# A change to a kernel

A Trainium2 kernel in raw Bass. Each change is traced through the code before it is run; then its result is given, and at the end why.

## The inputs

From the reference program:

~~~python
kernel_name = 'mk_flamingo_gated_d1_seqx_r8_68a506'
~~~

The reference program's inputs, by name, type and shape:

~~~text
x: float32 [8, 128, 256]
ctx_2048: float32 [8, 128, 256]
mask_Bx1x2048_fk1: float32 [8, 1, 256]
g_xattn: float32 [1]
g_ffn: float32 [1]
L0_xattn_Wq: float32 [128, 128]
L0_xattn_bq: float32 [128]
L0_xattn_Wk: float32 [128, 128]
L0_xattn_bk: float32 [128]
L0_xattn_Wv: float32 [128, 128]
L0_xattn_bv: float32 [128]
L0_ffn_W1: float32 [1024, 256]
L0_ffn_W2: float32 [256, 1024]
~~~

## The kernel

This version passes the check below. Parts that the changes do not touch are left out, as marked.

~~~python
from contextlib import ExitStack
import concourse.bass as bass
from concourse import mybir
F32 = mybir.dt.float32
BF16 = mybir.dt.bfloat16
F16 = mybir.dt.float16
ALU = mybir.AluOpType
ACT = mybir.ActivationFunctionType
AX_X = mybir.AxisListType.X
HD = 8
NEG_HI = 999424.0
NEG_LO = 576.0
EPS = 1e-5
ROUND = 1536.0
# ... lines 15 to 21 left out
def gated_block(nc, x, ctx_in, mask, g_xattn, g_ffn, Wq, bq, Wk, bk, Wv, bv, W1, W2, out):
    B, C, T = x.shape
    H = C // HD
    U = H // 2
    FF = W1.shape[0]
    PAIRS = B // 2
    SLOTS = B * U
    AHEAD = 7
    FC = FF // 128
    DC = T // 128
    PROBS = 4
    VEC = 3
    WN = FF * T
    VH = 32
    V_LEN = 2 * DC * H * VH
# ... lines 37 to 40 left out
    PIECES = 4
    with ExitStack() as ctx:
        def sb(name, shape, dt):
            return ctx.enter_context(nc.sbuf_tensor(name, shape, dt))
# ... lines 45 to 49 left out
        ps_max = psum("ps_max", [128, VEC, 512], F32)
        ps_pv = psum("ps_pv", [128, 512], F32)
        x_sb = sb("x_sb", [128, B, T], F32)
        c_sb = sb("c_sb", [128, B, T], F32)
        xn = sb("xn", [128, 2 * T], F32)
        mask_b = sb("mask_b", [128, B, T], F32)
        mask_t = sb("mask_t", [128, B, DC], F32)
        mask_s = sb("mask_s", [128, B, DC], F32)
# ... lines 58 to 62 left out
        bv_b = sb("bv_b", [128, 128], F32)
        gates = sb("gates", [128, 2], F32)
        tg = sb("tg", [128, 2], F32)
# ... lines 66 to 77 left out
        v_aug = sb("v_aug", [128, 2, V_LEN + VH], F32)
# ... lines 79 to 81 left out
        stats = sb("stats", [128, 2, 6], F32)
        mv = sb("mv", [128, 2, 2], F32)
        rstd = sb("rstd", [128, 2], F32)
# ... lines 85 to 87 left out
        nmx = sb("nmx", [128, 2, DC, H], F32)
        nm_rest = sb("nm_rest", [128, DC, U], F32)
        nm3 = sb("nm3", [128, 2, DC, NM], BF16)
        negm = sb("negm", [NM, 2, T], BF16)
        rec = sb("rec", [128, 2 * DC, U], F32)
        attT = sb("attT", [128, T], F32)
        wsum = sb("wsum", [128, 2], F32)
        wmean = sb("wmean", [128, 2], F32)
# ... lines 96 to 105 stand in the diff
        minus_mean2 = sb("minus_mean2", [128, 1], F32)
        y = sb("y", [128, T], F32)
# ... lines 108 to 121 stand in the diff
            vec_full vec_out mix_out exp_full exp_done tanh_done
            nm_ready shift0_in shift_in pv_done pv_copied
            ln2_stats y_ready y_max y_scale yq_ready h_max h_scale hq_ready h_half h_half_out rstd2_ready stored
            w_sum w_tot w_scaled w_rounded w_quant w_copied silu_done dve pool""".split()
        S = {n: sem(n) for n in names}
        ld_c = [sem(f"ctx_in{b}") for b in range(B)]
# ... lines 128 to 147 stand in the diff
        def by_entry(table, late):
# ... lines 149 to 181 stand in the diff
        vec_order, vec_ends, exp_order = [], [], []
        for s in range(-AHEAD, LAST):
            if 0 <= s < SLOTS:
                exp_order.append(("exp", s))
            if s + AHEAD < SLOTS:
                vec_order += [("max", 2 * (s + AHEAD)), ("max", 2 * (s + AHEAD) + 1)]
                vec_ends += [("max", 2 * (s + AHEAD)), ("max", 2 * (s + AHEAD) + 1)]
# ... lines 189 to 192 left out
        vec_end = {u: n for n, u in enumerate(vec_ends)}
# ... lines 194 to 196 left out
        exp_bank = [ps_exp[:, n // 2, 512 * (n % 2):512 * (n % 2 + 1)] for n in range(4)]
# ... lines 198 to 212 left out
        def _(sp):
            sp.dma_start(x_sb[:, 0, :], x[0]).then_inc(S["ld_x0"], 16)
            sp.dma_start(wqkv[:, 1, :], Wk).then_inc(S["ld_wk"], 16)
            sp.dma_start(wqkv[:, 0, :], Wq).then_inc(S["ld_wq"], 16)
            def load_mask(b0, b1, done):
                sp.dma_start(mask_b[:, b0:b1, :].rearrange("p b t -> p (b t)"),
                             mask[b0:b1].rearrange("b o t -> o (b t)").to_broadcast([128, (b1 - b0) * T])).then_inc(done, 16)
            flat = mask.rearrange("b o t -> o (b t)")
            sp.dma_start(mrow[:, 0:2 * T], flat[:, 0:2 * T].to_broadcast([AUG, 2 * T])).then_inc(S["ld_mrow0"], 16)
            load_mask(0, 2, S["ld_mask0"])
            sp.dma_start(mflat[:], mask.rearrange("b o (c s) -> (b o c) s", s=128)).then_inc(S["ld_mflat"], 16)
            def aug_to_rows(p, cols, done):
                n = cols.stop - cols.start
                for o in (1, 0):
                    m = aug_m[:, o, p * 2 * T + cols.start:p * 2 * T + cols.stop].unsqueeze(1).to_broadcast([AUG, U, n])
                    sp.dma_start(rows[MASK_ROW::STEP, p % PLACES, :, o, cols], m).then_inc(done, 16)
                    c = aug_s[:, o, cols].unsqueeze(1).to_broadcast([AUG, U, n])
                    sp.dma_start(rows[SHIFT_ROW::STEP, p % PLACES, :, o, cols], c).then_inc(done, 16)
            def part_to_rows(queue, o, p, k, cols, done):
                for g, by in enumerate(SEGMENTS):
                    if by[o] == k:
                        queue.dma_start(rows[g::STEP, p % PLACES, :, o, cols], parts[:, o, k, cols]).then_inc(done, 16)
            first = slice(0, T)
            sp.wait_ge(S["first_hi"], 1)
            part_to_rows(sp, 1, 0, 0, first, S["entry0_rows"])
            sp.wait_ge(S["aug_set0"], 2)
            sp.wait_ge(S["dve_consts"], 2)
            aug_to_rows(0, first, S["entry0_rows"])
            sp.wait_ge(S["first_mid"], 1)
            part_to_rows(sp, 1, 0, 1, first, S["entry0_rows"])
            sp.wait_ge(S["first_low"], 1)
            part_to_rows(sp, 1, 0, 2, first, S["entry0_rows"])
# ... lines 245 to 250 stand in the diff
                k, o = n // 2, 1 - n % 2
                sp.wait_ge(S[("qk_hi", "qk_mid", "qk_low")[k]], 2 * p + 2 - o)
# ... lines 253 to 269 stand in the diff
                sp.dma_start(dst, negm[:, half, :]).then_inc(S["shift_in"], 16)
            for s in range(-AHEAD, LAST):
                for what, b in of_entry(PE_AT, s):
# ... lines 273 to 279 stand in the diff
                        sp.wait_ge(S["aug_set"], 2)
# ... lines 281 to 292 stand in the diff
                        sp.dma_start(out[b], x_sb[:, b, :]).then_inc(S["stored"], 16)
            sp.wait_ge(S["stored"], 16 * B)
        @block.gpsimd
        def _(pool):
            n = [0]
# ... lines 298 to 313 left out
            pool.wait_ge(S["ln_stats"], 1)
            inverse_std(mv[:, 0:1, 1], rstd[:, 0:1], minus_half[:, 0:1]).then_inc(S["rstd_ready"], 1)
            pool.wait_ge(S["ld_mrow0"], 16)
            pool.wait_ge(S["dve_consts"], 1)
            first = slice(0, T)
            second = slice(T, 2 * T)
            rest = slice(2 * T, B * T)
            def mask_rows(cols, done):
                nc.gpsimd.tensor_scalar(aug_m[:, 1, cols], mrow[:, cols], aug_by[:, 0:1], aug_by[:, 1:2],
                                        ALU.mult, ALU.add).then_inc(done, 1)
                nc.gpsimd.tensor_scalar(aug_m[:, 0, cols], mrow[:, cols], aug_by[:, 2:3], 0.0, ALU.mult, ALU.add).then_inc(done, 1)
            mask_rows(first, S["aug_set0"])
            pool.wait_ge(S["ln_stats"], 2)
            link(inverse_std(mv[:, 1:2, 1], rstd[:, 1:2], minus_half[:, 0:1]))
            link(nc.gpsimd.tensor_scalar(minus_mean[:, 1:2], mv[:, 1:2, 0], -1.0, 0.0, ALU.mult, ALU.add))
            nc.gpsimd.tensor_scalar(xn[:, T:2 * T], x_sb[:, 1, :], minus_mean[:, 1:2], rstd[:, 1:2],
                                    ALU.add, ALU.mult).then_inc(S["xn_ready"], 1)
            mask_rows(second, S["aug_set0"])
            def mask_qk(o, p):
# ... lines 333 to 340 stand in the diff
            def qk_rest(o, p):
                cols = pair_cols(p)
                pool.wait_ge(S["qk_hi"], 2 * p + 2 - o)
                nc.gpsimd.tensor_tensor(qk[:, o, cols], qk[:, o, cols], parts[:, o, 0, cols], ALU.subtract).then_inc(S["qk_rest"], 1)
# ... lines 345 to 359 left out
            pool.wait_ge(S["ld_mrow"], 16)
# ... lines 361 to 370 left out
            def pair_normalise(p):
                pool.wait_ge(S["ln_stats"], p + 2)
                if p == 1:
                    pool.wait_ge(S["second_q"], 1)
                    pool.wait_ge(S["first_q"], 1)
                else:
                    pool.wait_ge(S["exp_full"], exp_at[("q", p - 1)] + 1)
                link(inverse_std(mv[:, :, 1], rstd[:], minus_half[:]))
                link(nc.gpsimd.tensor_scalar(minus_mean[:], mv[:, :, 0], -1.0, 0.0, ALU.mult, ALU.add))
                for i in range(2):
                    ins = nc.gpsimd.tensor_scalar(xn[:, i * T:(i + 1) * T], x_sb[:, 2 * p + i, :], minus_mean[:, i:i + 1],
                                                  rstd[:, i:i + 1], ALU.add, ALU.mult)
# ... lines 383 to 389 stand in the diff
                nc.gpsimd.tensor_tensor(v, v, m.to_broadcast([128, 2 * DC, H, HD]), ALU.mult).then_inc(S["v_ready"], 1)
            def normalise_y(b):
                pool.wait_ge(S["ln2_stats"], b + 1)
                link(inverse_std(mv2[:, 1:2], rstd2[:], minus_half[:, 0:1]))
                link(nc.gpsimd.tensor_scalar(minus_mean2[:], mv2[:, 0:1], -1.0, 0.0, ALU.mult, ALU.add))
                nc.gpsimd.tensor_scalar(y[:], x_sb[:, b, :], minus_mean2[:], rstd2[:], ALU.add, ALU.mult).then_inc(S["y_ready"], 1)
            def quant_scale(at, floor, per):
                link(nc.gpsimd.tensor_scalar(at[1], at[0], floor, per, ALU.max, ALU.mult))
                link(nc.gpsimd.tensor_tensor(at[2], at[1], minus_one[:], ALU.pow))
            def quantise_y(b):
                at = [ys[:, b, i:i + 1] for i in range(4)]
                pool.wait_ge(S["y_max"], b + 1)
# ... lines 402 to 404 left out
                nc.gpsimd.tensor_scalar(yq[:], y[:], at[2], ROUND, ALU.mult, ALU.add).then_inc(S["yq_ready"], 1)
                pool.wait_ge(S["w_scaled"], 2)
                nc.gpsimd.tensor_scalar(at[3], at[1], half_mean[:], None, ALU.mult).then_inc(S["y_scale"], 1)
            def quantise_h(b):
                at = [hs[:, b, i:i + 1] for i in range(6)]
                step = ys[:, b, 3:4]
                pool.wait_ge(S["h_max"], 2 * b + 2)
                link(nc.gpsimd.tensor_scalar(at[0], at[0], at[5], step, ALU.max, ALU.mult))
                link(nc.gpsimd.tensor_scalar(at[1], at[0], 1e-5, None, ALU.max))
                link(nc.gpsimd.tensor_tensor(at[2], at[1], minus_one[:], ALU.pow))
# ... lines 415 to 426 stand in the diff
                    if what in ("mask_k", "mask_q"):
                        mask_qk("qk".index(what[-1]), i)
                    if what in ("rest_k", "rest_q"):
                        qk_rest("qk".index(what[-1]), i)
                    if what in ("low_k", "low_q"):
                        qk_low("qk".index(what[-1]), i)
                    if what == "v":
                        mask_v(i)
                    if what == "y" and i not in Y_ON_DVE:
                        normalise_y(i)
                    if what == "rstd":
                        pool.wait_ge(S["ln2_stats"], i + 1)
                        inverse_std(mv2[:, 1:2], rstd2[:], minus_half[:, 0:1]).then_inc(S["rstd2_ready"], 1)
# ... lines 440 to 446 left out
        def _(act):
            act.dma_start(c_sb[:, 0, :], ctx_in[0]).then_inc(ld_c[0], 16)
            for o, bvec in ((0, bq), (1, bk)):
                act.dma_start(bias_r[o:o + 1, :], bvec.rearrange("(o c) -> o c", o=1)).then_inc(S["ld_bias"], 16)
            act.dma_start(x_sb[:, 1, :], x[1]).then_inc(S["ld_x1"], 16)
            act.dma_start(c_sb[:, 1, :], ctx_in[1]).then_inc(ld_c[1], 16)
            act.dma_start(wqkv[:, 2, :], Wv).then_inc(S["ld_wv"], 16)
            for o, g in ((0, g_xattn), (1, g_ffn)):
                act.dma_start(gates[:, o:o + 1], g.rearrange("(o c) -> o c", o=1).to_broadcast([128, 1])).then_inc(S["ld_gates"], 16)
            act.dma_start(bv_b[:], bv.rearrange("(o c) -> o c", o=1).to_broadcast([128, 128])).then_inc(S["ld_bv"], 16)
            def first_part(o, k):
                act.wait_ge(S["first_rest" if k else "first_qk"], 2 - o)
                nc.scalar.activation(parts[:, o, k, 0:T], qk[:, o, 0:T], ACT.Copy).then_inc(S["first_mid" if k else "first_hi"], 1)
# ... lines 460 to 468 left out
            def add_bias(o, p):
                cols = pair_cols(p)
                if p == 0:
                    act.wait_ge(S["bias_ready"], 1)
                    act.wait_ge(S["second_q" if o == 0 else "second_k"], 1)
                    src = second_bank["qk"[o]]
                else:
# ... lines 476 to 478 left out
                    if p == 1:
                        act.wait_ge(S["first_low"], 2)
                    src = ps_exp[:, n % 2, 0:2 * T]
                nc.scalar.activation(qk[:, o, cols], src, ACT.Identity, bias=bias[:, o:o + 1]).then_inc(S["qk_evac"], 1)
# ... lines 483 to 500 left out
            act.wait_ge(S["ld_gates"], 32)
            nc.scalar.activation(tg[:], gates[:], ACT.Tanh).then_inc(S["tg_ready"], 1)
            def sum_weights(w):
                act.wait_ge(S["ld_w2"] if w else S["ld_w1"], 16 * PIECES)
                nc.scalar.activation(w_q[w][:], w_nat[w][:], ACT.Abs, accum_out=wsum[:, w:w + 1]).then_inc(S["w_sum"], 1)
            def round_weights(w):
                act.wait_ge(S["w_scaled"], 2)
                act.wait_ge(S["w_sum"], w + 1)
                nc.scalar.activation(w_q[w][:], w_nat[w][:], ACT.Copy, bias=ROUND,
                                     scale=wscale[:, w:w + 1]).then_inc(S["w_rounded"], 1)
            def copy_weights(w):
                n = exp_at[(("w_turn1", "w_turn2")[w], 0)]
                act.wait_ge(S["exp_full"], n + 1)
                for half in range(2):
                    src = ps_exp[:, n % 2, 512 * half:512 * (half + 1)].bitcast(F16)
                    if w == 0:
                        dst = w1T[:, :, :].rearrange("d k (c p) -> d c k p", c=FC)[:, 4 * half:4 * half + 4]
                        src = src.rearrange("d (c k p) -> d c k p", c=4, k=DC)
                    else:
# ... lines 520 to 525 stand in the diff
                elif b >= 1:
                    act.wait_ge(S["shift_in"], 16 * (2 * b - 2 + half))
                nc.scalar.activation(negm[:, half, :], ps_pv[0:NM, SHIFT_COL:SHIFT_COL + T // 2].bitcast(BF16),
                                     ACT.Copy).then_inc(S["shift_out"], 1)
                if b == 0 and half == 0:
                    act.wait_ge(S["shift_out"], 1)
                    act.dma_start(rows[SHIFT_ROW::2 * STEP, 0, 0:UQ, 0, 0:T], negm[:, 0, :]).then_inc(S["shift0_in"], 16)
            for s in range(-AHEAD, LAST):
# ... lines 534 to 542 left out
                if s % 4 == 1:
# ... lines 544 to 547 left out
                    for what, i in of_entry(PE_AT, s):
                        if what in ("shift0", "shift1"):
                            copy_shift(i, int(what[-1]))
                if s % 4 == 1 and 5 <= s < SLOTS + 2:
                    q = (s - 3) // 2
                    act.wait_ge(S["pv_done"], q + 1)
# ... lines 554 to 559 stand in the diff
                    if what in ("w_round1", "w_round2"):
                        round_weights(int(what[-1]) - 1)
                    if what in ("w_turn1", "w_turn2"):
                        copy_weights(int(what[-1]) - 1)
                    if what in ("k", "q"):
                        add_bias("qk".index(what), i)
                    if what in ("hi_k", "hi_q"):
                        cast_hi("qk".index(what[-1]), i)
                    if what in ("mid_k", "mid_q"):
                        cast_mid("qk".index(what[-1]), i)
                    if what == "y_turn":
                        act.wait_ge(S["y_turned"], i + 1)
                        if i >= 1:
                            act.wait_ge(S["vec_full"], vec_at[("up1", i - 1)] + 1)
                        nc.scalar.activation(yT[:], ps_pv[:, Y_COL:Y_COL + T // 2].bitcast(F16), ACT.Copy,
                                             bias=-ROUND).then_inc(S["y_out"], 1)
                    if what in ("up0", "up1"):
# ... lines 577 to 585 stand in the diff
                        if i >= 1:
                            act.wait_ge(S["vec_full"], vec_at[("down", i - 1)] + 1)
                        if i in H_ON_DVE:
                            act.wait_ge(S["h_half"], 1)
                            nc.scalar.activation(hT[:, 0:512], ps_exp[:, n % 2, 0:256].bitcast(F16), ACT.Copy,
                                                 bias=-ROUND).then_inc(S["h_half_out"], 1)
                            act.wait_ge(S["exp_full"], n + 1)
                            nc.scalar.activation(hT[:, 512:1024], ps_exp[:, n % 2, 512:768].bitcast(F16), ACT.Copy,
                                                 bias=-ROUND).then_inc(S["mix_out"], 1)
                        else:
                            act.wait_ge(S["exp_full"], n + 1)
                            nc.scalar.activation(hT[:], ps_exp[:, n % 2, 0:512].bitcast(F16), ACT.Copy,
                                                 bias=-ROUND).then_inc(S["mix_out"], 1)
        @block.vector
        def _(dve):
# ... lines 601 to 617 left out
            nc.vector.tensor_scalar(aug_by[:, 1:2], aug_by[:, 0:1], -1.0, None, ALU.mult).then_inc(S["dve_consts"], 1)
            link(nc.vector.memset(aug_s[:], 0.0))
            nc.vector.tensor_scalar(aug_s[:, 1, :], aug_s[:, 1, :], aug_by[:, 5:6], None, ALU.add).then_inc(S["dve_consts"], 1)
            dve.wait_ge(S["ld_x0"], 16)
            entry_stats(0, 0).then_inc(S["ln_stats"], 1)
            dve.wait_ge(S["ld_bias"], 32)
            nc.vector.tensor_copy(bias_p[:].rearrange("r (i d u) -> r i d u", i=2, u=U),
                                  bias_r[:].rearrange("r (u i d) -> r i d u", u=U, i=2)).then_inc(S["bias_row"], 1)
            def turn_projection(o):
                dve.wait_ge(S["turned_w"], (1, 0, 3)[o] + 1)
                src = turn_bank["qkv"[o]][:, 0:128]
                if o < 2:
                    src = src.rearrange("c (u i d) -> c i d u", u=U, i=2)
                    dst = wT[:, o, :].rearrange("c (i d u) -> c i d u", i=2, u=U)
                    nc.vector.tensor_scalar(dst, src, HD ** -0.5 if o == 0 else 1.0, None, ALU.mult).then_inc(S["w_turned"], 1)
                else:
                    nc.vector.tensor_copy(wT[:, 2, :], src).then_inc(S["w_turned"], 1)
            turn_projection(1)
            turn_projection(0)
            dve.wait_ge(S["rstd_ready"], 1)
            nc.vector.tensor_scalar(xn[:, 0:T], x_sb[:, 0, :], mv[:, 0, 0:1], rstd[:, 0:1],
                                    ALU.subtract, ALU.mult).then_inc(S["xn_ready"], 1)
            dve.wait_ge(S["turned_w"], 3)
            nc.vector.tensor_copy(bias[:, 1:2], turn_bank["bias"][:, 1:2])
            nc.vector.tensor_scalar(bias[:, 0:1], turn_bank["bias"][:, 0:1], HD ** -0.5, None, ALU.mult).then_inc(S["bias_ready"], 1)
            dve.wait_ge(S["bias_ready"], 1)
            dve.wait_ge(S["ld_mask0"], 16)
            def first_masked(o):
                dve.wait_ge(S["first_k" if o else "first_q"], 1)
                nc.vector.scalar_tensor_tensor(out=qk[:, o, 0:T], in0=first_bank["qk"[o]], scalar=bias[:, o:o + 1],
                                               in1=mask_b[:, 0, :], op0=ALU.add, op1=ALU.mult).then_inc(S["first_qk"], 1)
            def first_rest(o):
                dve.wait_ge(S["first_hi"], 2 - o)
                nc.vector.tensor_tensor(qk[:, o, 0:T], qk[:, o, 0:T], parts[:, o, 0, 0:T], ALU.subtract).then_inc(S["first_rest"], 1)
            def first_low(o):
                dve.wait_ge(S["first_mid"], 2 - o)
                nc.vector.tensor_tensor(parts[:, o, 2, 0:T], qk[:, o, 0:T], parts[:, o, 1, 0:T], ALU.subtract).then_inc(S["first_low"], 1)
# ... lines 655 to 657 left out
            dve.wait_ge(S["ld_x1"], 16)
# ... lines 659 to 661 left out
            nc.vector.bn_aggr(mv[:, 1, :], stats[:, 1, :]).then_inc(S["ln_stats"], 1)
            first_low(0)
            turn_projection(2)
            dve.wait_ge(S["mask_turned"], 1)
            nc.vector.tensor_copy(mask_t[:].rearrange("s b c -> s (b c)"), turn_bank["mask"][:, 0:B * DC]).then_inc(S["positions"], 1)
            for i in range(2):
                link(nc.vector.memset(v_aug[:, i], 0.0))
                ins = nc.vector.memset(v_aug[:, i, 16:16 + V_LEN].rearrange("s (n d) -> s n d", d=VH)[:, :, HD:HD + 1], 1.0)
                ins.then_inc(S["v_clear"], 1)
            def pair_stats(p):
                dve.wait_ge(S["ld_x2"] if p == 1 else S["ld_x_rest"], 16)
                dve.wait_ge(S["xn_ready"], p + 1)
# ... lines 674 to 695 stand in the diff
                dve.wait_ge(S["vec_full"], at + 1)
                nc.vector.tensor_reduce(nmx[:, b % 2, :, u // UQ * U + hh * UQ + u % UQ],
                                        ps_max[:, at % VEC, :].rearrange("t (c s) -> t c s", c=DC), AX_X,
                                        ALU.max, negate=True).then_inc(S["vec_out"], 1)
            def split_shift(b, half):
                dve.wait_ge(S["vec_out"], vec_end[("max", 2 * (U * b + UQ * (half + 1)) - 1)] + 1)
                dve.wait_ge(S["nm_clear"], 1)
                if b >= 1:
                    dve.wait_ge(S["shift_turned"], 2 * b - 1 + half)
                src = nmx[:, b % 2, :, U * half:U * (half + 1)].rearrange("t c (i u) -> t c i u", i=2)
                to = [nm3[:, half].rearrange("t c (i k u) -> t k c i u", i=2, k=SHIFTS)[:, k] for k in range(PARTS)]
# ... lines 707 to 711 left out
            def weight_scales():
                at = vec_at[("w_total", 0)]
                dve.wait_ge(S["vec_full"], at + 1)
                dve.wait_ge(S["tg_ready"], 1)
                nc.vector.tensor_scalar(wmean[:], ps_max[:, at % VEC, 0:2], 1.0 / float(WN), 1e-5, ALU.mult, ALU.max).then_inc(S["vec_out"], 1)
                dve.wait_ge(S["vec_out"], vec_end[("w_total", 0)] + 1)
# ... lines 718 to 720 left out
            def attention_out(b):
# ... lines 722 to 727 left out
                nc.vector.tensor_tensor(attT[:].rearrange("t (i h d) -> t i h d", i=2 * DC, h=U),
                                        o_ps[:, :, 0:U * HD].rearrange("t i (h d) -> t i h d", h=U),
                                        rec[:].unsqueeze(3).to_broadcast([128, 2 * DC, U, HD]),
                                        ALU.mult).then_inc(S["vec_out"], 1)
            def add_attention(b):
                at, end = vec_at[("back", b)], vec_end[("back", b)]
                dve.wait_ge(S["vec_full"], at + 1)
                nc.vector.tensor_tensor(x_sb[:, b, :], x_sb[:, b, :], ps_max[:, at % VEC, 0:T], ALU.add).then_inc(S["vec_out"], 1)
                dve.wait_ge(S["vec_out"], end + 1)
                if b >= 1:
                    dve.wait_ge(S["y_ready"], b)
                link(nc.vector.bn_stats(stats2[:], x_sb[:, b, :]))
                nc.vector.bn_aggr(mv2[:], stats2[:]).then_inc(S["ln2_stats"], 1)
            def y_max(b):
                dve.wait_ge(S["y_ready"], b + 1)
                nc.vector.tensor_reduce(ys[:, b, 0:1], y[:], AX_X, ALU.max, apply_absolute_value=True).then_inc(S["y_max"], 1)
            def normalise_y(b):
                dve.wait_ge(S["rstd2_ready"], Y_ON_DVE.index(b) + 1)
                nc.vector.tensor_scalar(y[:], x_sb[:, b, :], mv2[:, 0:1], rstd2[:], ALU.subtract, ALU.mult).then_inc(S["y_ready"], 1)
            def quantise_y(b):
                at = [ys[:, b, i:i + 1] for i in range(4)]
                dve.wait_ge(S["y_max"], b + 1)
# ... lines 750 to 752 left out
                nc.vector.tensor_scalar(yq[:], y[:], at[2], ROUND, ALU.mult, ALU.add).then_inc(S["yq_ready"], 1)
                nc.vector.tensor_scalar(at[3], at[1], half_mean[:], None, ALU.mult).then_inc(S["y_scale"], 1)
            def quantise_h(b):
                at = [hs[:, b, i:i + 1] for i in range(6)]
                step = ys[:, b, 3:4]
                dve.wait_ge(S["h_max"], 2 * b + 2)
                dve.wait_ge(S["y_scale"], b + 1)
                link(nc.vector.tensor_scalar(at[0], at[0], at[5], step, ALU.max, ALU.mult))
                link(nc.vector.tensor_scalar(at[1], at[0], 1e-5, None, ALU.max))
                link(nc.vector.reciprocal(at[2], at[1]))
                link(nc.vector.tensor_scalar(at[3], at[2], step, 127.0, ALU.mult, ALU.mult))
# ... lines 764 to 779 stand in the diff
                dve.wait_ge(S["h_scale"], b + 1)
                dve.wait_ge(S["vec_full"], at + 1)
                nc.vector.scalar_tensor_tensor(out=x_sb[:, b, :], in0=ps_max[:, at % VEC, 0:T], scalar=hs[:, b, 4:5],
                                               in1=x_sb[:, b, :], op0=ALU.mult, op1=ALU.add).then_inc(S["vec_out"], 1)
            for s in range(-AHEAD, LAST):
# ... lines 785 to 790 stand in the diff
                    if what == "w_total":
                        weight_scales()
                    if what == "stats":
                        pair_stats(i)
                    if what == "v":
                        add_bias_v(i)
                    if what == "att":
                        attention_out(i)
                    if what == "back":
# ... lines 800 to 815 left out
        def _(pe):
# ... lines 817 to 819 left out
            def project_one(what, b, bank):
                if what == "k":
                    pe.wait_ge(ld_c[b], 16)
                    return nc.tensor.matmul(bank, wT[:, 1, :], c_sb[:, b, :], start=True, stop=True)
                pe.wait_ge(S["xn_ready"], b + 1)
# ... lines 825 to 828 left out
            pe.wait_ge(S["w_turned"], 1)
            project_one("k", 0, first_bank["k"]).then_inc(S["first_k"], 1)
            pe.wait_ge(S["bias_row"], 1)
            nc.tensor.transpose(turn_bank["bias"][:, 0:2], bias_p[:], ident[0:2, 0:2]).then_inc(S["turned_w"], 1)
            pe.wait_ge(S["w_turned"], 2)
            project_one("q", 0, first_bank["q"]).then_inc(S["first_q"], 1)
            turn_projection("v", "ld_wv")
            pe.wait_ge(S["ld_mflat"], 16)
            nc.tensor.transpose(turn_bank["mask"][:, 0:B * DC], mflat[:], ident[0:16, 0:16]).then_inc(S["mask_turned"], 1)
            project_one("k", 1, second_bank["k"]).then_inc(S["second_k"], 1)
            pe.wait_ge(S["w_turned"], 3)
            pe.wait_ge(S["positions"], 1)
            project_one("q", 1, second_bank["q"]).then_inc(S["second_q"], 1)
            def project(what, p, bank):
                if what != "q":
                    pe.wait_ge(ld_c[2 * p], 16)
                    pe.wait_ge(ld_c[2 * p + 1], 16)
                both = c_sb[:, 2 * p:2 * p + 2, :].rearrange("c b t -> c (b t)")
                if what == "q":
                    pe.wait_ge(S["xn_ready"], p + 2)
                    return nc.tensor.matmul(bank, wT[:, 0, :], xn[:], start=True, stop=True)
                if what == "k":
                    return nc.tensor.matmul(bank, wT[:, 1, :], both, start=True, stop=True)
                for j in range(2 * DC):
# ... lines 853 to 858 stand in the diff
                    pe.wait_ge(S["vec_out"], vec_end[vec_order[n - VEC]] + 1)
                elif n < 2:
                    pe.wait_ge(S["first_qk"], 2)
                elif n == 2:
                    pe.wait_ge(S["qk_evac"], 1)
# ... lines 864 to 870 stand in the diff
                    elif what in ("k", "q"):
                        pe.wait_ge(S["qk_evac"], 2 * i + 2 - "qk".index(what))
                    elif what in ("w_turn1", "w_turn2"):
                        pe.wait_ge(S["w_copied"], (2, 4)[what == "w_turn2"])
# ... lines 875 to 882 left out
            def turn_weights(w):
# ... lines 884 to 886 left out
                for j in range(16):
                    c, a = j // 2, j % 2
                    src = w_q[0][:, c * T + a * 128:c * T + (a + 1) * 128] if w == 0 else \
# ... lines 890 to 912 left out
            def attend(q, c):
                b, half = q // 4, q % 2
# ... lines 915 to 988 left out
            def down(b):
# ... lines 990 to 1061 left out
~~~

## The check

Each version is built for the chip and then run in the instruction-level simulator with its race detector on. The run must end, and the outputs must be finite and agree with the reference within bounds. A version can fail by a data race, a semaphore race, a deadlock, NaN or inf, wrong values, a read of memory that it has not written, or a refusal by the build. The simulator fills memory that was never written with NaN and refuses most reads of bytes that still belong to an earlier tile.

## Change 1, to the kernel above

~~~diff
--- before.py
+++ after.py
@@ -96,10 +96,14 @@
         wscale = sb("wscale", [128, 2], F32)
         half_mean = sb("half_mean", [128, 1], F32)
         gate_mean = sb("gate_mean", [128, 1], F32)
+        hb = sb("hb", [128, FF], F32)
         w1T = sb("w1T", [128, DC, FF], BF16)
         w2T = sb("w2T", [128, FC, T], BF16)
         w_nat = [sb(f"w{w + 1}_nat", [128, WN // 128], F32) for w in range(2)]
         w_q = [sb(f"w{w + 1}_q", [128, WN // 128], F16) for w in range(2)]
+        hb_last = w_nat[0][:, 0:FF]
+        def hb_of(b):
+            return hb_last if b == B - 1 else hb[:]
         stats2 = sb("stats2", [128, 6], F32)
         mv2 = sb("mv2", [128, 2], F32)
         rstd2 = sb("rstd2", [128, 1], F32)
@@ -108,14 +112,13 @@
         yq = sb("yq", [128, T], F16)
         yT = sb("yT", [128, T], BF16)
         ys = sb("ys", [128, B, 4], F32)
-        hb = sb("hb", [128, FF], F32)
         hs = sb("hs", [128, B, 6], F32)
         hq = sb("hq", [128, FF], F16)
         hT = sb("hT", [128, FF], BF16)
-        names = """ld_x0 ld_x1 ld_x2 ld_x_rest ld_mask0 ld_mask_rest ld_mrow0 ld_mrow ld_mflat ld_wq ld_wk ld_wv ld_bias ld_bv ld_gates ld_w1 ld_w2
+        names = """ld_x0 ld_x1 ld_x2 ld_x_rest ld_mask0 ld_mask1 ld_mask_rest ld_mrow0 ld_mrow ld_mflat ld_wq ld_wk ld_wv ld_bias ld_bv ld_gates ld_w1 ld_w2
             eye eye16 consts dve_consts nm_clear aug_set0 aug_set tg_ready
             turned_w w_turned bias_row bias_ready mask_turned mask_ready positions
-            ln_stats rstd_ready xn_ready first_k first_q first_qk first_hi first_rest first_mid first_low
+            ln_stats rstd_ready xn_ready first_k first_q first_qk first_hi first_rest first_mid first_low first_v v_bias
             entry0_rows shift_turned shift_out y_turned y_out
             second_k second_q qk_evac qk_masked qk_hi qk_rest qk_mid qk_low
             v_ready v_clear
@@ -128,20 +131,20 @@
         ld_c = ld_c[0:3] + [ld_c[2]] + [ld_c[4]] * (B - 4)
         qk_rows = [sem(f"qk_rows_in{p}") for p in range(PAIRS)]
         aug_rows = [sem(f"aug_rows_in{p}") for p in range(PAIRS)]
-        PE_ENTRY = {"shift0": -3, "shift1": 1, "att": 10, "back": 12, "y_turn": 17, "up0": 19, "up1": 21,
-                    "h_turn": 27, "down": 30}
-        DVE_ENTRY = {"nm0": 3 - AHEAD, "nm1": 7 - AHEAD, "att": 10, "back": 12, "y_max": 14, "silu0": 19, "silu1": 21,
-                     "h_max0": 22, "h_max1": 23, "down": 30}
-        POOL_ENTRY = {"y": 12, "y_quant": 14, "h_quant": 23}
-        PE_LATE = {B - 3: {"up1": 20, "h_turn": 23, "down": 24},
-                   B - 2: {"back": 11, "y_turn": 13, "up0": 14, "up1": 15, "h_turn": 18, "down": 20},
-                   B - 1: {"back": 11, "y_turn": 13, "up0": 14, "up1": 14, "h_turn": 16, "down": 17}}
-        DVE_LATE = {B - 3: {"silu1": 20, "h_max0": 20, "h_max1": 21, "down": 24},
-                    B - 2: {"back": 11, "y": 11, "y_max": 11, "y_quant": 11, "silu0": 14, "silu1": 15, "h_max0": 15, "h_max1": 16,
-                            "down": 20},
+        PE_ENTRY = {"shift0": -3, "shift1": 1, "att": 10, "back": 12, "y_turn": 17, "up0": 21, "up1": 23, "h_turn": 30, "down": 35}
+        DVE_ENTRY = {"nm0": 3 - AHEAD, "nm1": 7 - AHEAD, "att": 10, "back": 12, "y_max": 14, "silu0": 22, "silu1": 24,
+                     "h_max0": 23, "h_max1": 25, "down": 35}
+        POOL_ENTRY = {"y": 12, "y_quant": 14, "h_quant": 25}
+        PE_LATE = {B - 4: {"h_turn": 27, "down": 28},
+                   B - 3: {"up1": 22, "h_turn": 24, "down": 25},
+                   B - 2: {"up0": 19, "up1": 19, "h_turn": 23, "down": 24},
+                   B - 1: {"back": 11, "y_turn": 13, "up0": 14, "up1": 14, "h_turn": 17, "down": 18}}
+        DVE_LATE = {B - 4: {"down": 28},
+                    B - 3: {"silu0": 21, "silu1": 22, "h_max0": 22, "h_max1": 22, "down": 25},
+                    B - 2: {"y": 12, "y_max": 12, "y_quant": 12, "silu0": 19, "silu1": 20, "h_max0": 20, "h_max1": 20, "down": 24},
                     B - 1: {"back": 11, "y": 11, "y_max": 11, "y_quant": 11, "silu0": 14, "silu1": 14, "h_max0": 15, "h_max1": 15,
-                            "h_quant": 15, "down": 17}}
-        POOL_LATE = {B - 3: {"h_quant": 21}, B - 2: {"rstd": 11, "h_quant": 16}, B - 1: {"rstd": 11}}
+                            "h_quant": 15, "down": 18}}
+        POOL_LATE = {B - 3: {"h_quant": 22}, B - 2: {"rstd": 12, "h_quant": 20}, B - 1: {"rstd": 11}}
         Y_ON_DVE, H_ON_DVE = (B - 2, B - 1), (B - 1,)
         STEPS = ("shift0", "shift1", "nm0", "nm1", "att", "back", "rstd", "y", "y_max", "y_quant", "y_turn", "up0", "up1", "silu0", "silu1",
                  "h_max0", "h_max1", "h_quant", "h_turn", "down")
@@ -149,33 +152,38 @@
             steps = [{**table, **late.get(b, {})} for b in range(B)]
             return [{w: at[w] for w in STEPS if w in at} for at in steps]
         PE_AT, DVE_AT, POOL_AT = by_entry(PE_ENTRY, PE_LATE), by_entry(DVE_ENTRY, DVE_LATE), by_entry(POOL_ENTRY, POOL_LATE)
-        PE_PAIR = {"k": -10, "q": -9}
-        DVE_PAIR = {"stats": -12}
-        ACT_PAIR = {"k": -10, "q": -9, "hi_k": -9, "hi_q": -8, "mid_k": -8, "mid_q": -7}
-        POOL_PAIR = {"xn": -12, "mask_k": -10, "mask_q": -9, "rest_k": -9, "rest_q": -8, "low_k": -8, "low_q": -7}
-        ROWS_AT = -8
+        PE_PAIR = {"k": -14, "q": -13}
+        DVE_PAIR = {"stats": -16}
+        ACT_PAIR = {"k": -14, "q": -13, "hi_k": -12, "hi_q": -11, "mid_k": -10, "mid_q": -9}
+        POOL_PAIR = {"xn": -15, "mask_k": -14, "mask_q": -13, "rest_k": -12, "rest_q": -11, "low_k": -10, "low_q": -9}
+        PE_FIRST = {"k": -12, "q": -8}
+        DVE_FIRST = {"stats": -12}
+        ACT_FIRST = {"k": -12, "q": -8, "hi_k": -9, "hi_q": -7, "mid_k": -8, "mid_q": -6}
+        POOL_FIRST = {"mask_k": -12, "xn": -11, "mask_q": -8, "rest_k": -9, "rest_q": -7, "low_k": -8, "low_q": -6}
+        ROWS_FIRST, ROWS_AT = -7, -10
         V_AT = -7
+        MASK_V_AT = -2
         X_REST_AT, WEIGHTS_AT = 1, 3
         W_AT = {"w_sum1": 8, "w_sum2": 12, "w_total": 13, "w_round1": 14, "w_round2": 15, "w_clip1": 15, "w_clip2": 16,
                 "w_turn1": 17, "w_turn2": 20}
         W_DVE = {"w_total": 13}
-        LAST = U * (B - 1) + 18
+        LAST = U * (B - 1) + 19
         def of_entry(table, s):
             return [(w, b) for b in range(B) for w, at in table[b].items() if s == U * b + at]
-        def of_pair(table, s):
-            return [(w, p) for p in range(1, PAIRS) for w, at in table.items() if s == max(2 * U * p - AHEAD + at, 1 - AHEAD)]
+        def of_pair(table, first, s):
+            return [(w, p) for p in range(1, PAIRS) for w, at in (first if p == 1 else table).items() if s == 2 * U * p - AHEAD + at]
         def of_weights(s, table=W_AT):
             return [(w, 0) for w, at in table.items() if s == at]
         def of_v(s):
-            return [("v", p) for p in range(PAIRS) if s == (2 * U * p + V_AT if p else -1)]
+            return [("v", p) for p in range(1, PAIRS) if s == 2 * U * p + V_AT]
         def pe_events(s):
-            return of_weights(s) + of_pair(PE_PAIR, s) + of_v(s) + of_entry(PE_AT, s)
+            return of_weights(s) + of_pair(PE_PAIR, PE_FIRST, s) + of_v(s) + of_entry(PE_AT, s)
         def dve_events(s):
-            return of_entry(DVE_AT, s) + of_weights(s, W_DVE) + of_v(s) + of_pair(DVE_PAIR, s)
+            return of_entry(DVE_AT, s) + of_weights(s, W_DVE) + of_v(s) + of_pair(DVE_PAIR, DVE_FIRST, s)
         def act_events(s):
-            return of_weights(s) + of_entry(PE_AT, s) + of_pair(ACT_PAIR, s)
+            return of_weights(s) + of_entry(PE_AT, s) + of_pair(ACT_PAIR, ACT_FIRST, s)
         def pool_events(s):
-            return of_weights(s) + of_entry(POOL_AT, s) + of_v(s) + of_pair(POOL_PAIR, s)
+            return of_weights(s) + of_entry(POOL_AT, s) + of_v(s) + of_pair(POOL_PAIR, POOL_FIRST, s)
         MIX = ("h_turn",)
         ON_VEC = ("w_total", "v", "att", "back", "up0", "up1", "down")
         VEC_END = {"w_total": "w_total", "v": "v", "att": "att", "back": "back", "silu0": "up0", "silu1": "up1", "down": "down"}
@@ -245,6 +253,7 @@
             sp.dma_start(mrow[:, 2 * T:B * T], flat[:, 2 * T:B * T].to_broadcast([AUG, (B - 2) * T])).then_inc(S["ld_mrow"], 16)
             sp.dma_start(x_sb[:, 2:4, :], x[2:4].rearrange("b c t -> c b t")).then_inc(S["ld_x2"], 16)
             sp.dma_start(c_sb[:, 2:4, :], ctx_in[2:4].rearrange("b c t -> c b t")).then_inc(ld_c[2], 16)
+            load_mask(2, 4, S["ld_mask1"])
             sp.wait_ge(S["aug_set0"], 4)
             aug_to_rows(0, slice(T, 2 * T), aug_rows[0])
             def pair_part(p, n):
@@ -253,17 +262,7 @@
                 part_to_rows(sp, o, p, k, pair_cols(p), qk_rows[p])
             for n in range(2 * PARTS):
                 pair_part(0, n)
-            load_mask(2, B, S["ld_mask_rest"])
-            def load_weights(n):
-                w, i = n // PIECES, n % PIECES
-                c0, c1 = FC // PIECES * i, FC // PIECES * (i + 1)
-                if w == 0:
-                    sp.dma_start(w_nat[0].rearrange("p (c d) -> p c d", c=FC)[:, c0:c1],
-                                 W1.rearrange("(c p) d -> p c d", p=128)[:, c0:c1]).then_inc(S["ld_w1"], 16)
-                else:
-                    f0, f1 = FF // PIECES * i, FF // PIECES * (i + 1)
-                    sp.dma_start(w_nat[1].rearrange("p (a f) -> p a f", a=DC)[:, :, f0:f1],
-                                 W2.rearrange("(a p) f -> p a f", p=128)[:, :, f0:f1]).then_inc(S["ld_w2"], 16)
+            load_mask(4, B, S["ld_mask_rest"])
             def send_shift(b, half):
                 sp.wait_ge(S["shift_out"], 2 * b + half + 1)
                 dst = rows[SHIFT_ROW::2 * STEP, b // 2 % PLACES, UQ * half:UQ * (half + 1), 0, (b % 2) * T:(b % 2 + 1) * T]
@@ -273,7 +272,7 @@
                     if what in ("shift0", "shift1") and (what, b) != ("shift0", 0):
                         send_shift(b, int(what[-1]))
                 for p in range(1, PAIRS):
-                    at = s - (2 * U * p - AHEAD + ROWS_AT)
+                    at = s - (2 * U * p - AHEAD + (ROWS_FIRST if p == 1 else ROWS_AT))
                     if at == -4:
                         if p >= PLACES:
                             sp.wait_ge(S["exp_full"], exp_at[("exp", 2 * U * (p - PLACES + 1) - 1)] + 1)
@@ -281,12 +280,6 @@
                         aug_to_rows(p, slice(0, 2 * T), aug_rows[p])
                     if 0 <= at < 2 * PARTS:
                         pair_part(p, at)
-                if 0 <= s - WEIGHTS_AT < 2 * PIECES:
-                    load_weights(s - WEIGHTS_AT)
-                if s == X_REST_AT:
-                    sp.dma_start(x_sb[:, 4:B, :], x[4:B].rearrange("b c t -> c b t")).then_inc(S["ld_x_rest"], 16)
-                if s == X_REST_AT + 1:
-                    sp.dma_start(c_sb[:, 4:B, :], ctx_in[4:B].rearrange("b c t -> c b t")).then_inc(ld_c[4], 16)
                 for what, b in of_entry(DVE_AT, s):
                     if what == "down":
                         sp.wait_ge(S["vec_out"], vec_end[("down", b)] + 1)
@@ -333,8 +326,8 @@
                 m = 2 * p + 1 - o
                 cols = pair_cols(p)
                 pool.wait_ge(S["qk_evac"], m + 1)
-                if p == 1:
-                    pool.wait_ge(S["ld_mask_rest"], 16)
+                if p:
+                    pool.wait_ge(S["ld_mask1" if p == 1 else "ld_mask_rest"], 16)
                 nc.gpsimd.tensor_tensor(qk[:, o, cols], qk[:, o, cols],
                                         mask_b[:, 2 * p + cols.start // T:2 * p + 2, :].rearrange("p b t -> p (b t)"),
                                         ALU.mult).then_inc(S["qk_masked"], 1)
@@ -383,7 +376,10 @@
                 ins.then_inc(S["xn_ready"], 1)
             def mask_v(p):
                 pool.wait_ge(S["mask_ready"], 1)
-                pool.wait_ge(S["vec_out"], vec_end[("v", p)] + 1)
+                if p:
+                    pool.wait_ge(S["vec_out"], vec_end[("v", p)] + 1)
+                else:
+                    pool.wait_ge(S["v_bias"], 1)
                 v = v_aug[:, p % 2, 16:16 + V_LEN].rearrange("s (i n) -> s i n", i=2 * DC)
                 v = v.rearrange("s i (h d) -> s i h d", h=H)[:, :, :, 0:HD]
                 m = mask_s[:, 2 * p:2 * p + 2, :].rearrange("s b c -> s (b c)").unsqueeze(2).unsqueeze(3)
@@ -415,12 +411,14 @@
                 link(nc.gpsimd.tensor_scalar(at[3], at[2], step, 127.0, ALU.mult, ALU.mult))
                 if b >= 1:
                     pool.wait_ge(S["exp_full"], exp_at[("h_turn", b - 1)] + 1)
-                nc.gpsimd.tensor_scalar(hq[:], hb[:], at[3], ROUND, ALU.mult, ALU.add).then_inc(S["hq_ready"], 1)
+                nc.gpsimd.tensor_scalar(hq[:], hb_of(b), at[3], ROUND, ALU.mult, ALU.add).then_inc(S["hq_ready"], 1)
                 nc.gpsimd.tensor_scalar(at[4], at[1], gate_mean[:], None, ALU.mult).then_inc(S["h_scale"], 1)
             def clip_weights(w):
                 pool.wait_ge(S["w_rounded"], w + 1)
                 nc.gpsimd.tensor_scalar(w_q[w][:], w_q[w][:], ROUND + 1.0, ROUND - 1.0, ALU.min, ALU.max).then_inc(S["w_quant"], 1)
             for s in range(-AHEAD, LAST):
+                if s == MASK_V_AT:
+                    mask_v(0)
                 for what, i in pool_events(s):
                     if what == "xn":
                         pair_normalise(i)
@@ -520,6 +518,16 @@
                         dst = w2T[:, 4 * half:4 * half + 4, :]
                         src = src.rearrange("f (c d) -> f c d", c=4)
                     nc.scalar.activation(dst, src, ACT.Copy, bias=-ROUND).then_inc(S["w_copied"], 1)
+            def load_weights(n):
+                w, i = n // PIECES, n % PIECES
+                c0, c1 = FC // PIECES * i, FC // PIECES * (i + 1)
+                if w == 0:
+                    act.dma_start(w_nat[0].rearrange("p (c d) -> p c d", c=FC)[:, c0:c1],
+                                 W1.rearrange("(c p) d -> p c d", p=128)[:, c0:c1]).then_inc(S["ld_w1"], 16)
+                else:
+                    f0, f1 = FF // PIECES * i, FF // PIECES * (i + 1)
+                    act.dma_start(w_nat[1].rearrange("p (a f) -> p a f", a=DC)[:, :, f0:f1],
+                                 W2.rearrange("(a p) f -> p a f", p=128)[:, :, f0:f1]).then_inc(S["ld_w2"], 16)
             def copy_shift(b, half):
                 if b == 1 and half == 0:
                     act.wait_ge(S["shift0_in"], 16)
@@ -554,6 +562,12 @@
                     if q // 4:
                         act.wait_ge(S["vec_full"], vec_at[("att", q // 4 - 1)] + 1)
                     nc.scalar.activation(pv_sb[:, q // 2 % 2, :], ps_pv[:, 0:T], ACT.Copy).then_inc(S["pv_copied"], 1)
+                if 0 <= s - WEIGHTS_AT < 2 * PIECES:
+                    load_weights(s - WEIGHTS_AT)
+                if s == X_REST_AT:
+                    act.dma_start(x_sb[:, 4:B, :], x[4:B].rearrange("b c t -> c b t")).then_inc(S["ld_x_rest"], 16)
+                if s == X_REST_AT + 1:
+                    act.dma_start(c_sb[:, 4:B, :], ctx_in[4:B].rearrange("b c t -> c b t")).then_inc(ld_c[4], 16)
                 for what, i in act_events(s):
                     if what in ("w_sum1", "w_sum2"):
                         sum_weights(int(what[-1]) - 1)
@@ -577,9 +591,9 @@
                         n, o = vec_at[(what, i)], 512 * int(what[-1])
                         act.wait_ge(S["vec_full"], n + 1)
                         act.wait_ge(S["y_scale"], i + 1)
-                        if i >= 1:
+                        if 1 <= i < B - 1:
                             act.wait_ge(S["hq_ready"], i)
-                        nc.scalar.activation(hb[:, o:o + 512], ps_max[:, n % VEC, :], ACT.Tanh,
+                        nc.scalar.activation(hb_of(i)[:, o:o + 512], ps_max[:, n % VEC, :], ACT.Tanh,
                                              scale=ys[:, i, 3:4]).then_inc(S["tanh_done"], 1)
                     if what == "h_turn":
                         n = exp_at[(what, i)]
@@ -674,22 +688,27 @@
                 for i in range(2):
                     ins = entry_stats(i, 2 * p + i)
                 ins.then_inc(S["ln_stats"], 1)
+            def set_bias_v(p, src):
+                out_v = v_aug[:, p % 2, 16:16 + V_LEN].rearrange("s (i h d) -> s i h d", i=2 * DC, h=H)[:, :, :, 0:HD]
+                in_v = src.rearrange("s (i h d) -> s i h d", i=2 * DC, h=H)
+                by = bv_b[:].rearrange("s (i h d) -> s i h d", i=1, h=H).to_broadcast([128, 2 * DC, H, HD])
+                return nc.vector.tensor_tensor(out_v, in_v, by, ALU.add)
             def add_bias_v(p):
                 at = vec_at[("v", p)]
-                if p == 0:
-                    dve.wait_ge(S["tg_ready"], 1)
-                    dve.wait_ge(S["positions"], 1)
-                    nc.vector.tensor_scalar(mask_s[:], mask_t[:], tg[:, 0:1], None, ALU.mult).then_inc(S["mask_ready"], 1)
-                    dve.wait_ge(S["ld_bv"], 16)
-                if p < 2:
-                    dve.wait_ge(S["v_clear"], p + 1)
+                if p == 1:
+                    dve.wait_ge(S["v_clear"], 2)
                 else:
                     dve.wait_ge(S["pv_done"], U * (p - 1))
                 dve.wait_ge(S["vec_full"], at + 1)
-                out_v = v_aug[:, p % 2, 16:16 + V_LEN].rearrange("s (i h d) -> s i h d", i=2 * DC, h=H)[:, :, :, 0:HD]
-                in_v = ps_max[:, at % VEC, :].rearrange("s (i h d) -> s i h d", i=2 * DC, h=H)
-                by = bv_b[:].rearrange("s (i h d) -> s i h d", i=1, h=H).to_broadcast([128, 2 * DC, H, HD])
-                nc.vector.tensor_tensor(out_v, in_v, by, ALU.add).then_inc(S["vec_out"], 1)
+                set_bias_v(p, ps_max[:, at % VEC, :]).then_inc(S["vec_out"], 1)
+            dve.wait_ge(S["v_clear"], 1)
+            dve.wait_ge(S["first_v"], 1)
+            dve.wait_ge(S["ld_bv"], 16)
+            set_bias_v(0, exp_bank[0]).then_inc(S["v_bias"], 1)
+            def mask_by_gate():
+                dve.wait_ge(S["tg_ready"], 1)
+                dve.wait_ge(S["positions"], 1)
+                nc.vector.tensor_scalar(mask_s[:], mask_t[:], tg[:, 0:1], None, ALU.mult).then_inc(S["mask_ready"], 1)
             def row_max(g, hh):
                 b, u = g // U, g % U
                 at = vec_at[("max", 2 * g + hh)]
@@ -764,16 +783,16 @@
                 dve.wait_ge(S["exp_full"], exp_at[("h_turn", b - 1)] + 1)
                 for half in range(2):
                     o = slice(512 * half, 512 * (half + 1))
-                    nc.vector.tensor_scalar(hq[:, o], hb[:, o], at[3], ROUND, ALU.mult, ALU.add).then_inc(S["hq_ready"], 1)
+                    nc.vector.tensor_scalar(hq[:, o], hb_of(b)[:, o], at[3], ROUND, ALU.mult, ALU.add).then_inc(S["hq_ready"], 1)
                 nc.vector.tensor_scalar(at[4], at[1], gate_mean[:], None, ALU.mult).then_inc(S["h_scale"], 1)
             def silu(b, half):
                 at, o = vec_at[(f"up{half}", b)], 512 * half
                 dve.wait_ge(S["tanh_done"], 2 * b + half + 1)
-                nc.vector.scalar_tensor_tensor(out=hb[:, o:o + 512], in0=hb[:, o:o + 512], scalar=1.0, in1=ps_max[:, at % VEC, :],
+                nc.vector.scalar_tensor_tensor(out=hb_of(b)[:, o:o + 512], in0=hb_of(b)[:, o:o + 512], scalar=1.0, in1=ps_max[:, at % VEC, :],
                                                op0=ALU.add, op1=ALU.mult).then_inc(S["vec_out"], 1)
             def h_max(b, half):
                 dve.wait_ge(S["vec_out"], vec_end[(f"up{half}", b)] + 1)
-                nc.vector.tensor_reduce(hs[:, b, 5 * half:5 * half + 1], hb[:, 512 * half:512 * (half + 1)], AX_X, ALU.max,
+                nc.vector.tensor_reduce(hs[:, b, 5 * half:5 * half + 1], hb_of(b)[:, 512 * half:512 * (half + 1)], AX_X, ALU.max,
                                         apply_absolute_value=True).then_inc(S["h_max"], 1)
             def add_ffn(b):
                 at = vec_at[("down", b)]
@@ -785,6 +804,8 @@
                 if s + AHEAD < SLOTS:
                     row_max(s + AHEAD, 0)
                     row_max(s + AHEAD, 1)
+                if s == MASK_V_AT:
+                    mask_by_gate()
                 for what, i in dve_events(s):
                     if what in ("nm0", "nm1"):
                         split_shift(i, int(what[-1]))
@@ -853,6 +874,8 @@
                     ins = nc.tensor.matmul(bank[:, j * 128:(j + 1) * 128], both[:, j * 128:(j + 1) * 128],
                                            wT[:, 2, :], start=True, stop=True)
                 return ins
+            pe.wait_ge(S["w_turned"], 3)
+            project("v", 0, exp_bank[0]).then_inc(S["first_v"], 1)
             def take_vec(u):
                 n = vec_at[u]
                 if n >= VEC:
@@ -864,7 +887,9 @@
                 return ps_max[:, n % VEC, :]
             def take_exp(u):
                 n = exp_at[u]
-                if n >= 2:
+                if n < 2:
+                    pe.wait_ge(S["v_bias"], 1)
+                else:
                     what, i = exp_order[n - 2]
                     if what == "exp":
                         pe.wait_ge(S["exp_done"], i + 1)
~~~

### Trace

1. The diff by hunks.
 - `hb` moves up; `hb_last` is a view of `w_nat[0]`, and `hb_of(b)` picks it for the last entry.
 - New semaphores are `ld_mask1`, `first_v` and `v_bias`.
 - The entry, late and pair tables change, with separate `*_FIRST` tables for p=1. `v` drops p=0. `LAST` grows by one.
 - SP splits the mask load. The weight, x and c loads move to the ACT queue.
 - `mask_qk` waits per pair, and `mask_v(0)` runs at s=-2.
 - The ACT `hq_ready` wait is dropped for entry B-1.
 - The v(0) bias add moves before the DVE loop and reads `exp_bank[0]`. `mask_by_gate` runs at s=-2.
 - PE projects v(0) into `exp_bank[0]`, and `take_exp` waits on `v_bias` for n<2.

2. Sizes. The up halves of 512 give FF=1024, and the input shapes with HD=8 give B=8, T=256, DC=2, U=8, in line with the flip with `ident[0:16, 0:16]` of B*DC rows. `w_nat[0]` has FF*T/128 = 2048 F32 columns, so `0:FF` is in bounds. `hb` is only moved, so space does not grow.

3. Does `hb_last` overwrite weights still needed? `w_nat[0]` is read by `sum_weights(0)` (s=8) and `round_weights(0)` (s=14), both on ACT. The writer is ACT's Tanh at s=8*7+14=70, after `act.wait_ge(S["vec_full"], n + 1)`. That up matmul needs w1T, which came through `w_rounded`, `w_quant` and `w_copied`. The weight DMA was waited for by `ld_w1`. The chain covers both reads.

4. Does dropping `hq_ready` for i=B-1 expose `hb`? Pool's `quantise_h(6)` reads `hb[:]` while Tanh of entry 7 writes `hb_last`: disjoint bytes. Silu and `h_max` of entry 7 use `hb_of(b)` as well, after `tanh_done` and `vec_out`. For 1..6 the wait remains. `hq` itself is kept by `dve.wait_ge(S["exp_full"], exp_at[("h_turn", b - 1)] + 1)`, which also puts DVE's `hq_ready` increments after Pool's.

5. v(0) into `exp_bank[0]`: who used that bank earlier? The bank maps are left out. PE has already waited `w_turned` 3 and `positions` 1, so the q, k, v and mask turn banks have been read. DVE's bias copies precede the third `w_turned` in its strict FIFO, with `bias_ready` waited between. `first_bank` and the second k are tied to vec units 0 to 2 by `first_qk` and `qk_evac`. The second q bank is not printed; nothing printed places it in `exp_bank[0]`.

6. Is the bank safe afterwards? DVE waits `first_v`, reads 512 columns (4 matmuls of 128), then raises `v_bias`. The first exp unit is now k(1) at s=16-7-12=-3, n=0, and exp(0) at s=0 is n=1. Both pass `pe.wait_ge(S["v_bias"], 1)`. Later units follow n-2 waits. PE write and DVE read of one bank are thus ordered, as the Trainium skill demands per bank and quadrant.

7. Does v(0) deadlock? DVE needs `v_clear` 1 (own memset), `first_v` and `ld_bv` (early ACT DMA). PE needs `w_turned` 3, raised earlier on DVE, and `ld_c[0]`, `ld_c[1]`. Neither depends on the loop.

8. `mask_v(0)` waits `mask_ready` and `v_bias`. `mask_by_gate` waits `tg_ready`, raised by ACT before its loop, and `positions`. `mask_s` has that one writer. No `("v", 0)` vec unit remains to be looked up: `of_v` starts at 1, and `add_bias_v(1)` waits `v_clear` 2.

9. Pair 1 by step: stats -3, k -3, xn -2, hi_k 0, rest_k 0, low_k and mid_k 1, q 1, hi_q and rest_q 2, mid_q and low_q 3. At s=-3 ACT's bias add waits PE, and Pool's `mask_k` waits ACT and `ld_mask1`. At s=1 Pool runs `mask_q` before `low_k`; ACT runs q before mid_k. PE's q needs `xn_ready` 3 from Pool at -2. No circle. Rows go out at 2..7, before max slots 16 at s=9.

10. Pair 2: stats 9 (waits `ld_x_rest`, issued by ACT at s=1), xn 10 (after q(1)), k 11, q 12, hi 13/14, mid 15/16, rows 15..20, against slot 32 at s=25. SP reaches at=-4 at s=11. If PLACES is 2 it waits exp(15), so SP stands until PE's s=15. Can that block exp(15)? Its entry-1 shift went out at s=9; the next, entry 2's shift0 at s=13, serves slot 16 onward. ACT's copy for it needs `shift_in` counts from entry 1. PE's k and q at 11 and 12 do not need SP. Nothing in that window depends on the stalled queue.

11. Moved DMAs on ACT: pieces 0..3 at s=3..6 precede `sum_weights(0)` at 8; pieces 4..7 at 7..10 precede 12. Each increments 16, giving 64 = 16*PIECES. x and c leave at s=1 and 2, ahead of stats at 9 and k at 11. No destination is read sooner.

12. Middle trip of the entry tables: up0 21, tanh, silu0 22, up1 23, silu1 24, `h_max1` 25, `h_quant` 25, `h_turn` 30, down 35. After up0 at n, step 22 takes max units n+1 and n+2; n+3 at step 23 waits silu0, which DVE runs at 22. Three slots suffice. The next entry's tanh at 29 follows `h_quant` at 25.

13. Tail, relative to entry 7: up0(6), up1(6), back(7) at 11; DVE order silu0(6), back(7), silu1(6). The units hold three separate banks, and `vec_end` counts DVE order. `h_max`(6) 12, Pool `h_quant`(6) 12, up0/up1(7) 14 after both silus, `h_turn`(6) 15, `h_quant`(7) 15 waiting for it, down(6) 16, `h_turn`(7) 17, down(7) 18 < LAST's 19. Entry 3's down and entry 4's `h_turn` share a step, but `of_entry` issues entry 3 first, and ACT waits that down before writing hT.

14. `y` at 12 on DVE for entry 6 waits `rstd2_ready`, which Pool raises at 12 after `ln2_stats`. DVE's back precedes y through STEPS order. Entry 5's Pool reads of `y` lie earlier in Pool's queue.

15. Weighing: no printed line yields a fault. The riskiest access is PE's v(0) write to `exp_bank[0]`, with its early occupant partly unseen; `pe.wait_ge(S["w_turned"], 3)` with `positions` closes it toward the turn banks, and `v_bias` closes it forward. The forecast is a pass, with the residual risk in a race on that bank or in the retimed tables.

Verdict before the run: it passes the check (chance of passing: 77 in 100).

### Result

The version failed with a semaphore race.

~~~text
SemaphoreRace: DVE (I-1863) waits for semaphore $177 h_scale >= 7, which can be met by Pool (I-570) (incremented it to 7) and also by DVE (I-1861) (incremented it to 8): on hardware the wait may pass after either.
~~~

## Trying a fix

The waiter is `add_ffn(6)`: `dve.wait_ge(S["h_scale"], b + 1)` asks for 7. Pool's `quantise_h(6)` makes the seventh increment; DVE's `quantise_h(7)` makes the eighth. Change 1 moved entry 6's DVE `down` from 20 to 24, so from step 12 to 16 relative to entry 7, while `h_quant` of entry 7 stays at 15. DVE therefore raises `h_scale` before it waits for 7. Its `exp_full` wait for `h_turn(6)` likely orders it after Pool's `hq_ready`, but Pool raises `h_scale` one instruction later. DVE's increment is thus ordered after neither the wait nor Pool's increment, and `hs[:, 6, 4:5]` may be unwritten. The repair can order it after Pool's; a wait there keeps the new table. The similar `y_scale` and `yq_ready` hand-overs follow Pool through `rstd2_ready`.

~~~diff
--- before.py
+++ after.py
@@ -785,4 +785,5 @@
                     o = slice(512 * half, 512 * (half + 1))
                     nc.vector.tensor_scalar(hq[:, o], hb_of(b)[:, o], at[3], ROUND, ALU.mult, ALU.add).then_inc(S["hq_ready"], 1)
+                dve.wait_ge(S["h_scale"], b)
                 nc.vector.tensor_scalar(at[4], at[1], gate_mean[:], None, ALU.mult).then_inc(S["h_scale"], 1)
             def silu(b, half):
~~~

The only DVE increment of `h_scale` now follows a wait for 7, which only Pool's seven increments can meet, so it cannot stand in for one of them in `add_ffn(6)`. Pool's `quantise_h(6)` needs entry 6's maxima, which DVE issued at step 12, and nothing DVE does after the new wait, so no deadlock should arise. No space or other count changes. The remaining risk is a second race behind this one in the retimed tables or the left-out bank maps. Chance of passing: 85 in 100.

The patched version passed the check.

The run confirms that the race on `h_scale` is gone, and the check reported no other fault behind it; the patched version was not run on a chip. The patch cures the fault and keeps the whole retimed table. It gives up a small overlap: DVE's `at[4]` write for entry 7 can no longer run before Pool's for entry 6 has ended. The wait could also stand earlier in DVE's `quantise_h`. The order through `exp_full` is a reading of left-out PE lines.

## Why change 1 failed

For a wait for at least a count, an increment that it did not count is safe when it comes after the wait, or after the increments that the wait counted. This rule is settled from the check's own source. Before the change the first half held: entry 6's `down` stood at s=48+20=68 and entry 7's `h_quant` at s=56+15=71, in one DVE queue. At s=72 that order was lost; the patched version supplies the second half.

On a chip the stale read is possible, since no printed line orders the write. It is likely rare, because transposes, a copy and `down(6)` intervene; not run.

The trace in hindsight. Step 13 listed the fatal pair, "`h_quant`(7) 15" and "down(6) 16", but looked at banks, the `vec_end` order, the wait for `h_turn`(6), `LAST` and `hT`. It never looked at `h_scale`, so it left unasked whether the count 7 still told Pool's result from DVE's. Step 4 examined this two-engine question for `hq_ready` and named the `exp_full` wait, but did not carry it to the next instruction's `h_scale`, which that wait does not cover.

The printed lines showed it: `then_inc(S["h_scale"], 1)` in both `quantise_h` functions, `dve.wait_ge(S["h_scale"], b + 1)` in `add_ffn`, and the tables giving 71 before 72 where the older ones gave 71 after 68. Step 15's "no printed line yields a fault" was therefore false. Its residual risk, a race on `exp_bank[0]` or in the retimed tables, pointed in part at the right place but named no semaphore.

To carry over. When a schedule table moves a wait or an increment, list every engine that increments that semaphore. Check that an increment from the second engine, formerly issued after the wait, has not slipped ahead of it without an order against the first engine's.
